# Routed tokens: running key-value sums, feed-forward and gating, added to the input

A Trainium2 kernel in Tile, and a series of changes to it. Each change is traced through the code, then its result is given.

A first part normalises token blocks, routes them to eight experts and stores running key-value sums, with PE, DVE and ScalarE held to program order. The second part takes the chosen tokens in `NP` = 2 passes, and each matrix product is done as seven quarter products, each operand split into a high and a low float32r part. Every step `n` runs `multiply(n)`, where a product is planned for it, and then its hooks in the order of `PHASES`, from `"load"` to `"raw"`. The five quarters in `raw` pass in turn between `left_weights` and `right_weights`, and `sp` gives row tiles from the slots of tag `"s4"`. Tile derives waits from the order in which the code reads and writes each tile.

## The inputs

The reference program's inputs, by name, type and shape:

~~~text
L0_attn_x: float32 [4, 1024, 1024]
L0_attn_Wq: float32 [1024, 1024]
L0_attn_bq: float32 [1024]
L0_attn_Wk: float32 [1024, 1024]
L0_attn_bk: float32 [1024]
L0_attn_Wv: float32 [1024, 1024]
L0_attn_bv: float32 [1024]
L0_attn_Wo: float32 [1024, 1024]
L0_attn_bo: float32 [1024]
L0_ffn_router_w: float32 [8, 1024]
L0_ffn_w1: float32 [4096, 1024]
L0_ffn_b1: float32 [4096]
L0_ffn_w2: float32 [1024, 4096]
L0_ffn_b2: float32 [1024]
~~~

## The kernel

This version passes the check below. Parts that the changes do not touch are left out, as marked.

~~~python
from contextlib import ExitStack
import concourse.bass as bass
import concourse.tile as tile
from concourse import mybir
from concourse._compat import with_exitstack
from concourse.masks import make_identity, make_upper_triangular
F32 = mybir.dt.float32
F32R = mybir.dt.float32r
BF16 = mybir.dt.bfloat16
I32 = mybir.dt.int32
AF = mybir.ActivationFunctionType
ALU = mybir.AluOpType
AX = mybir.AxisListType
PSUM = bass.MemoryType.PSUM
DRAM = bass.MemoryType.DRAM
P = 128
NT = 4096
D = 1024
NF = 4096
NE = 8
CAP = 256
NSEL = NE * CAP
HEAD = NSEL + CAP
L = 1024
BT = 512
NJ = BT // P
DC = D // P
NQ = 4
SQ = 32
NA = P // SQ
FQ = D // NA
NB = BT // SQ
KC = 2
NK = DC // KC
NC = NT // P
EPS = 1e-5
NXIN = 4
TP = 2 * BT
NP = NSEL // TP
AHEAD = 3
@with_exitstack
def tile_first_tokens(
    ctx: ExitStack,
    tc: tile.TileContext,
    x: bass.AP,
# ... lines 46 to 57 left out
):
    nc = tc.nc
    cp = ctx.enter_context(tc.tile_pool(name="const", bufs=1))
    dp = ctx.enter_context(tc.tile_pool(name="dp", bufs=1, space=DRAM))
    big = ctx.enter_context(tc.tile_pool(name="big", bufs=2))
    early = ctx.enter_context(tc.tile_pool(name="early", bufs=1))
    ht = early.tile([P, 4, BT], F32, name="ht")
    first = ctx.enter_context(ExitStack())
    gone = ctx.enter_context(ExitStack())
    kp = first.enter_context(tc.tile_pool(name="kp", bufs=1))
    wp = first.enter_context(tc.tile_pool(name="wp", bufs=AHEAD))
    tp = first.enter_context(tc.tile_pool(name="tp", bufs=2))
    xp = gone.enter_context(tc.tile_pool(name="xp", bufs=2, side="right"))
    wrp = gone.enter_context(tc.tile_pool(name="wrp", bufs=AHEAD, side="right"))
    trp = first.enter_context(tc.tile_pool(name="trp", bufs=2, space=PSUM))
    mmp = first.enter_context(tc.tile_pool(name="mmp", bufs=4, space=PSUM))
    xnd = dp.tile([nt, D], F32, name="xnd")
    kvs = dp.tile([nt, D], F32, name="kvs")
    lst = dp.tile([nt, 2], I32, name="lst")
    xtd = [dp.tile([7 * P, 2 * 4 * BT], F32, name=f"xtd_{p}") for p in range(NP)]
    ident = kp.tile([P, P], F32, name="ident")
    make_identity(nc, ident)
    tri = kp.tile([P, P], BF16, name="tri")
    make_upper_triangular(nc, tri, val=1.0, diag=True)
    ones_b = kp.tile([P, P], BF16, name="ones_b")
    nc.gpsimd.memset(ones_b, 1.0)
    ones = kp.tile([P, BT], F32, name="ones")
    nc.gpsimd.memset(ones, 1.0)
    mhalf = kp.tile([P, 1], F32, name="mhalf")
    nc.gpsimd.memset(mhalf, -0.5)
    acol = cp.tile([P, 1], F32, name="acol")
    for a in range(NA):
        nc.gpsimd.memset(acol[a * SQ : (a + 1) * SQ], float(a))
    ssum = kp.tile([2 * NE, NE], F32, name="ssum")
    nc.gpsimd.tensor_tensor(
        ssum, ident[: 2 * NE, 0:NE], ident[: 2 * NE, NE : 2 * NE], ALU.add
    )
    x0 = big.tile([P, 2, NJ, D], F32, tag="xt", name="x0")
    for j in range(NJ):
        nc.sync.dma_start(x0[:, 0, j], x[j * P : (j + 1) * P, :])
    lg = kp.tile([P, NE, NC], F32, name="lg")
    carry = kp.tile([P, 6 * DC], F32, name="carry")[:, :DC]
    def load_piece(src, n):
        wr = wrp.tile([P, DC, P], F32, tag="wr", name=f"wr_{n}")
        nc.sync.dma_start(wr, src)
        return wr
    def split_piece(pool, wr, n):
        ws = pool.tile([P, 2, DC, P], F32R, tag="ws", name=f"ws_{n}")
        split((ws[:, 0], ws[:, 1]), wr)
        return ws
    class Stream:
        def __init__(self, pool, ahead, srcs, name):
            self.pool, self.ahead, self.srcs, self.name = pool, ahead, srcs, name
            self.loaded, self.split, self.used = [], [], 0
        def load(self, upto):
            while len(self.loaded) < min(upto, len(self.srcs)):
                n = f"{self.name}{len(self.loaded)}"
                self.loaded.append(load_piece(self.srcs[len(self.loaded)], n))
        def prepare(self, upto):
            while len(self.split) < min(upto, len(self.srcs)):
                j = len(self.split)
                self.load(j + 1)
                self.split.append(split_piece(self.pool, self.loaded[j], f"{self.name}{j}"))
        def next(self, ahead=None):
            i = self.used
            self.used += 1
            self.prepare(i + (ahead or self.ahead))
            self.load(i + 2 * self.ahead - 1)
            return self.split[i]
    def products(ps, ws, mv, c0=0, c1=BT):
        for k in range(DC):
            nc.tensor.matmul(ps, ws[:, 0, k], mv[:, 0, k, c0:c1], start=k == 0, stop=False)
            nc.tensor.matmul(ps, ws[:, 0, k], mv[:, 1, k, c0:c1], start=False, stop=False)
            nc.tensor.matmul(ps, ws[:, 1, k], mv[:, 0, k, c0:c1], start=False, stop=k == DC - 1)
    def split(dst, src):
        nc.scalar.copy(dst[0], src)
        nc.vector.tensor_tensor(dst[1], src, dst[0].bitcast(F32), ALU.subtract)
    def apart(ins, group):
        tc.declare_no_dep(ins.ins, group=group, reason="rows of their own")
        tc.add_to_no_dep_group(group, ins.ins)
    tasks = []
    def put(items, at=0, every=1):
        for i, stages in enumerate(items):
            for k, stage in enumerate(stages, at + i * every):
                while len(tasks) <= k:
                    tasks.append([])
                if stage:
                    tasks[k].append(stage)
    def step():
        if tasks:
            for t in tasks.pop(0):
                t()
    def finish():
        while tasks:
            step()
    def moments(xin, n):
        st = tp.tile([P, 2, 6], F32, tag="st", name=f"st_{n}")
        for h in range(2):
            nc.vector.bn_stats(st[:, h], xin[:, h * 512 : (h + 1) * 512])
        mv = tp.tile([P, 2], F32, tag="mv", bufs=3, name=f"mv_{n}")
        nc.vector.bn_aggr(mv, st)
        ve = tp.tile([P, 1], F32, tag="ve", bufs=3, name=f"ve_{n}")
        nc.vector.tensor_scalar(ve, mv[:, 1:2], EPS, None, ALU.add)
        r = tp.tile([P, 1], F32, tag="r", bufs=3, name=f"r_{n}")
        nc.gpsimd.tensor_tensor(r, ve, mhalf, ALU.pow)
        return mv, ve, r
    def normed(xin, mv, ve, r, n, xn=None):
        t = tp.tile([P, 1], F32, tag="nt", name=f"nt_{n}")
# ... lines 166 to 168 left out
        if xn is None:
            xn = xp.tile([P, D], F32, tag="xn", name=f"xn_{n}")
# ... lines 171 to 179 left out
    def part_of(t, a):
        return t[a * SQ : (a + 1) * SQ]
    in_order = [False]
    def in_turn(ins):
        if not in_order[0]:
            tc.keep_in_program_order(ins)
    def turned(dst, g):
        t = nc.vector.transpose(
            dst.rearrange("p c (b j) -> p b c j", j=SQ),
            g.rearrange("p (b c i) -> p b c i", b=NA, i=SQ),
        )
        in_turn(t)
    def columns(xt, c0, c1):
        w = xt.shape[-1]
        return slice(c0 % w, c0 % w + c1 - c0)
    def into_xt(xt, j, pt):
        cols = columns(xt, j * P, (j + 1) * P)
        split((xt[:, 0, :, cols], xt[:, 1, :, cols]), pt)
    def turn_rows(xt, j, g, n):
        pt = trp.tile([P, DC, P], F32, tag="tr", name=f"pt_{n}")
        turned(pt, g)
        into_xt(xt, j, pt)
    def by_chunk(t, order):
        return t.rearrange(f"p ({order} i) -> p a c i", a=NA, c=DC)
    def first_items(xt):
        def item(j):
            t = {}
            xj, nj = x0[:, 0, j], x0[:, 1, j]
            def stats():
                t["m"] = moments(xj, f"0_{j}")
            def turn():
                pt = trp.tile([P, DC, P], F32, tag="tr", name=f"pt_0_{j}")
                for c in range(DC):
                    nc.tensor.transpose(pt[:, c], nj[:, c * P : (c + 1) * P], ident)
                into_xt(xt, j, pt)
            def norm():
                normed(by_chunk(xj, "a c"), *t["m"], f"0_{j}", by_chunk(nj, "c a"))
            return stats, norm, turn
        return [item(j) for j in range(NJ)]
    def prep_item(xt, b, j, store):
# ... lines 220 to 222 left out
        def rows_in():
            t["x"] = xp.tile([P, D], F32, tag="xin", bufs=NXIN, name=f"xin_{n}")
            nc.sync.dma_start(t["x"], x[r0 : r0 + P, :])
        def stats():
            if store:
                nc.sync.dma_start(out[r0 : r0 + P, :], t["x"])
            t["m"] = moments(t["x"], n)
        def norm():
            t["n"] = normed(t["x"], *t["m"], n)
        def norm_out():
            nc.sync.dma_start(xnd[r0 : r0 + P, :], t["n"])
        def norm_in():
            g = xp.tile([P, D], F32, tag="xin", bufs=NXIN, name=f"xg_{n}")
            for a, src in enumerate(by_quarter(xnd, r0, NA)):
                nc.sync.dma_start(part_of(g, a).rearrange("p (b f) -> p b f", b=NA), src)
            t["g"] = g
# ... lines 239 to 242 left out
    def router(xt, b, j0, j1):
        w = (j1 - j0) * P
        cols = columns(xt, j0 * P, j1 * P)
        pl = mmp.tile([P, BT], F32, tag="mm", name=f"pl_{b}_{j0}")[:, :w]
# ... lines 247 to 252 left out
        lt = tp.tile([2 * NE, BT], F32, tag="t512", bufs=5, name=f"lt_{b}_{j0}")
        nc.scalar.copy(lt[:, :w], pl[: 2 * NE])
        def total():
            pr = mmp.tile([P, NJ, NE], F32, tag="mm", name=f"pr_{b}_{j0}")
# ... lines 257 to 263 left out
    def router_item(xt, b, j0=0, j1=NJ):
        t = {}
        def logits():
            t["total"] = router(xt, b, j0, j1)
        return [logits, lambda: t["total"]()]
    def put_block(xt, b, at, j0=0, j1=NJ, store=True):
        for j, k in zip(range(j0, j1), at):
            put([prep_item(xt, b, j, store)], k)
        put([router_item(xt, b, j0, j1)], at[j1 - j0 - 1] + 8)
    def elu1(ps, bcol, n, w):
        kb = tp.tile([P, BT], F32, tag="t512", bufs=5, name=f"kb_{n}")[:, :w]
        nc.scalar.activation(kb, ps, AF.Identity, bias=bcol)
        ex = tp.tile([P, BT], F32, tag="t512", bufs=5, name=f"ex_{n}")[:, :w]
# ... lines 277 to 281 left out
    stores = []
    def store_sums(**queue):
        while stores:
            stores.pop(0)(**queue)
    class Part:
        def __init__(self, xt, b, c0=0, c1=BT):
            self.xt, self.b, self.c0, self.c1 = xt, b, c0, c1
            self.w, self.r0 = c1 - c0, b * BT + c0
            self.x0 = columns(xt, c0, c1).start
            self.nb = self.w // SQ
        def chunk(self, e):
            self.n = f"{self.b}_{self.c0}_{e}"
            self.ps = [
                mmp.tile([P, BT], F32, tag="mm", name=f"p{a}_{self.n}")[:, : self.w]
                for a in "kv"
            ]
        def products(self, i, ws, c0=0, c1=None):
            c1 = self.w if c1 is None else c1
            products(self.ps[i][:, c0:c1], ws, self.xt, self.x0 + c0, self.x0 + c1)
        def keys(self, e):
            self.ph = elu1(self.ps[0], bk[:, e : e + 1], self.n, self.w)
        def sums(self, e, end=False):
            ph, w, r0 = self.ph, self.w, self.r0
            nc.vector.scalar_tensor_tensor(
                ph, self.ps[1], bv[:, e : e + 1], ph, ALU.add, ALU.mult
            )
            ks = tp.tile([P, BT], F32, tag="t512", bufs=5, name=f"ks_{self.n}")[:, :w]
            nc.vector.tensor_tensor_scan(
                ks, ones[:, :w], ph, 0.0 if r0 % L == 0 else carry[:, e : e + 1],
                ALU.mult, ALU.add,
            )
            nc.vector.tensor_copy(carry[:, e : e + 1], ks[:, w - 1 : w])
            h, c = divmod(e, DC // 2)
            if c == 0:
                tag, bufs, nb = ("ke", 1, self.nb) if end else ("kr", 2, NB)
                self.rows = kq.tile(
                    [P, nb, DC // 2, SQ], F32, tag=tag, bufs=bufs, name=f"kr_{self.n}"
                )
            nc.vector.transpose(
                self.rows[:, : self.nb, c], ks.rearrange("p (b j) -> p b j", j=SQ)
            )
            if c == DC // 2 - 1:
                def store(t=self.rows[:, : self.nb], queue=nc.scalar):
                    for a, dst in enumerate(by_quarter(kvs, r0, self.nb, h * FQ // 2, FQ // 2)):
                        queue.dma_start(dst, part_of(t, a).rearrange("p b c i -> p b (c i)"))
                stores.append(store)
# ... lines 328 to 357 left out
    def routing(rp, ncol):
        def t3(name, dt=F32):
            return rp.tile([P, NE, ncol], dt, name=f"{name}_{ncol}")
        def t2(name, dt=F32):
            return rp.tile([P, ncol], dt, name=f"{name}_{ncol}")
        def over_e(a):
            return a.rearrange("p e c -> p c e")
        def wide(a):
            return a.unsqueeze(1).to_broadcast([P, NE, ncol])
# ... lines 367 to 372 left out
        oh = rp.tile([P, NE, 2, ncol], BF16, name=f"oh_{ncol}")
        ohf = oh.rearrange("p e k c -> p (e k c)")
        keep_on = rp.tile([P, NE, 2 * ncol], F32, name=f"keep_on_{ncol}")
        rank = t3("rank")
        work = rp.tile([P, NE, 2, ncol], F32, name=f"work_{ncol}")
        row = rp.tile([P, ncol, 2], I32, name=f"row_{ncol}")
# ... lines 379 to 409 left out
        def places():
            pp = mmp.tile([P, 512], F32, tag="mm", name=f"pp_{ncol}")[:, :w]
            nc.tensor.matmul(pp, tri, ohf, start=True, stop=True)
            pa = mmp.tile([P, 512], F32, tag="mm", name=f"pa_{ncol}")[:, :w]
            nc.tensor.matmul(pa, ones_b, ohf, start=True, stop=True)
            cnt = rp.tile([P, NE], F32, name=f"cnt_{ncol}")
# ... lines 416 to 419 left out
            inc = rp.tile([P, w], F32, name=f"inc_{ncol}")
# ... lines 421 to 435 left out
        def slots():
            p2 = mmp.tile([P, 2, ncol], F32, tag="mm", name=f"p2_{ncol}")
# ... lines 438 to 461 left out
    def new_xt(n):
        return big.tile([P, 2, DC, BT], F32R, tag="xt", name=f"xt_{n}")
    class Slots:
        def __init__(self, s):
            self.s = s
            self.it = cp.tile([P, NJ, 2], I32, name=f"it_{s}")
            self.half = cp.tile([P, 2, NJ], I32, name=f"half_{s}")
            self.raw = cp.tile([P, NB, 1], I32, name=f"raw_{s}")
            self.at = cp.tile([P, NB, 1], I32, name=f"at_{s}")
            self.eighth = cp.tile([P, 2, NB], I32, name=f"eighth_{s}")
        def places(self):
# ... lines 473 to 482 left out
            )
        def load(self):
            rows_ap = lst[self.s * BT : (self.s + 1) * BT, :]
            in_turn(nc.gpsimd.dma_start(self.it, rows_ap.rearrange("(j p) w -> p j w", p=P)))
            for h in range(2):
                nc.gpsimd.tensor_scalar(
                    self.eighth[:, h], self.at[:, :, 0], 2.0, float(h), ALU.mult, ALU.add
                )
                nc.gpsimd.tensor_scalar(
                    self.half[:, h], self.it[:, :, 0], 2.0, float(h), ALU.mult, ALU.add
                )
        def weight(self, j):
            return self.it.bitcast(F32)[:, j, 1:2]
        def quarters(self, g, src, j):
            for b in range(NA):
                gather(
                    g[:, b * FQ : (b + 1) * FQ],
                    src.rearrange("n (a f) -> (n a) f", a=NA),
                    self.at[:, j * NA + b],
                )
        def eighths(self, g, src, h, j):
            for b in range(NA):
# ... lines 505 to 508 left out
                )
    def gather(dst, src, idx):
        in_turn(
            nc.gpsimd.indirect_dma_start(
                out=dst,
                out_offset=None,
                in_=src,
                in_offset=bass.IndirectOffsetOnAxis(ap=idx, axis=0),
            )
        )
    def xprep_items(p, buf):
        def item(j):
            g, v = {}, {}
            def fetch():
                for i in range(2):
                    g[i] = buf(f"g{p}_{j}_{i}")
                    slots[2 * p + i].quarters(g[i], xnd, j)
            def turn():
                for i in range(2):
                    r = buf(f"x{p}_{j}_{i}")
                    turned(r.rearrange("p (c t) -> p c t", c=DC), g[i])
                    v[0, i], v[1, i] = r[:, :BT], r[:, BT:]
            def out_of(i, src):
                o = buf(f"o{p}_{j}_{i}")
                oh = o.bitcast(F32R).rearrange("p (u h k t) -> h p u k t", u=2, h=2, k=2)
                split((oh[0], oh[1]), src.rearrange("p (u k t) -> p u k t", u=2, k=2))
                dst = xtd[p].rearrange("(i p) (s t) -> i p s t", i=7, s=8)[i - 1]
                nc.gpsimd.dma_start(
                    dst[:, :, j * P : (j + 1) * P], o.rearrange("p (s t) -> p s t", s=8)
                )
            def plain(i):
                out_of(i, v[i - 1, 0])
            def sums():
                t = one(f"t{p}_{j}")
                v["t1"], v["t2"] = t[:, :BT], t[:, BT:]
                nc.vector.tensor_tensor(v["t1"], v[0, 1], v[0, 0], ALU.subtract)
                nc.vector.tensor_tensor(v["t2"], v[1, 1], v["t1"], ALU.subtract)
                out_of(6, v["t2"])
            def sum7():
                nc.vector.tensor_tensor(v[0, 1], v[1, 1], v[0, 1], ALU.subtract)
                out_of(7, v[0, 1])
            def sum4():
                nc.vector.tensor_tensor(v[1, 0], v[1, 0], v["t2"], ALU.subtract)
                out_of(4, v[1, 0])
            return (
                fetch, turn, lambda: plain(1), lambda: plain(2), sums, sum7,
                lambda: out_of(5, v["t1"]), sum4, lambda: out_of(3, v[1, 1]),
            )
        return [item(j) for j in range(NJ)]
    def kv_srcs(blocks):
        return [w[e] for _ in range(blocks) for e in range(DC) for w in (wk, wv)]
    nhead = nt // BT
    chead = nt % BT
    srcs = kv_srcs(nhead)
    stream = Stream(wp, AHEAD, srcs, "w")
    stream.load(2)
    bs = cp.tile([P, 3 * DC + NF // P], F32, name="bs")
    nc.sync.dma_start(bs, bias)
    bq, bk, bv = (bs[:, i * DC : (i + 1) * DC] for i in range(3))
    b1 = bs[:, 3 * DC :]
    rw_raw = kp.tile([P, DC, NE], F32, name="rw_raw")
    nc.sync.dma_start(rw_raw, rw)
    rws = kp.tile([P, DC, 2 * NE], F32R, name="rws")
    def store_x0():
        for j in range(NJ):
            nc.sync.dma_start(out[j * P : (j + 1) * P, :], x0[:, 0, j])
    def store_n0(j):
        xn = xp.tile([P, D], F32, tag="xn", name=f"n0_{j}")
        nc.vector.tensor_copy(by_chunk(xn, "a c"), by_chunk(x0[:, 1, j], "c a"))
        nc.sync.dma_start(xnd[j * P : (j + 1) * P, :], xn)
    order = {mybir.EngineType.PE, mybir.EngineType.DVE, mybir.EngineType.Activation}
    kq = first.enter_context(tc.tile_pool(name="kq", bufs=2))
    slots = [Slots(s) for s in range(NSEL // BT)]
    def chosen_items():
        def item(i, j):
            g = xp.tile([P, D], F32, tag="xin", bufs=NXIN, name=f"gx_{i}_{j}")
            def turn():
                turned(
                    work[:, 2 * i : 2 * i + 2, :, j * P : (j + 1) * P].rearrange(
                        "p h c t -> p (h c) t"
                    ),
                    g,
                )
            slots[i].quarters(g, xnd, j)
            return turn
        return [lambda i=i, j=j: item(i, j) for i in range(2) for j in range(NJ)]
    def chosen_sums():
        nc.vector.tensor_tensor(work[:, 2], work[:, 3], work[:, 2], ALU.subtract)
        nc.vector.tensor_tensor(ht, work[:, 2], work[:, 0], ALU.add)
    def left_quarter(dst, src, i, j, queue=nc.sync, **how):
        queue.dma_start(
            dst.rearrange("p m (k f) -> p m k f", k=4),
            src[4 * i : 4 * i + 4, :, 4 * j : 4 * j + 4].rearrange("m p k f -> p m k f"),
            **how,
        )
    later = {}
    uid = [0]
    def name(n):
        uid[0] += 1
        return f"{n}_{uid[0]}"
    class Unit:
        def __init__(self, side, i):
# ... lines 611 to 613 left out
            if self.t is None:
                pool = later["fu" if place < 2 else "fp"]
                self.t = pool.tile([P, 2, 2 * BT], F32R, tag=tag, name=name(side))
        def cast(self, src):
            self.src = src
            shape = dict(a=src.shape[1])
            self.parts = [self.t[:, h].rearrange("p (a f) -> p a f", **shape) for h in range(2)]
            nc.scalar.copy(self.parts[0], src)
        def low(self):
            nc.vector.tensor_tensor(
                self.parts[1], self.src, self.parts[0].bitcast(F32), ALU.subtract
            )
    def by_chunks(t):
        return [t[:, 2 * u : 2 * u + 2] for u in range(2)]
    def by_blocks(t):
        return [t[:, :, u * 2 * P : (u + 1) * 2 * P] for u in range(2)]
    raw = [early.tile([P, 4, BT], F32, name=f"raw_{i}") for i in range(2)]
    begun = {"a": [], "b": []}
    def room_for_units():
        gone.close()
        later["fu"] = ctx.enter_context(
            tc.tile_pool(name="fu", bufs=1, side="right", reuse_waits="tile")
        )
# ... lines 637 to 644 left out
    with tc.manual_schedule(engines=order), tc.tile_pool(name="rp", bufs=1) as rp:
# ... lines 646 to 653 left out
        def router_weights():
            split((rws[:, :, 0:NE], rws[:, :, NE : 2 * NE]), rw_raw)
        xh = None
        for b in range(nhead):
# ... lines 658 to 662 left out
            if b < nhead - 1:
                nxt = new_xt(f"{b + 1}")
                put_block(nxt, b + 1, (0, 1, 2, 4) if b == nhead - 2 else (0, 2, 4, 6))
            if b == nhead - 3 and chead:
                xh = kp.tile([P, 2, DC, BT // 2], F32R, name="xh")
                put_block(xh, nhead, (8, 10), 0, chead // P)
            if b == nhead - 2:
                route = routing(rp, nt // P)
                put([[route[0]]])
                put([[f] for f in route[1:4]], at=14)
                put([[route[4]]], at=16)
                put([[sl.places] for sl in slots[:2]], at=17)
            if b == nhead - 1:
                if chead:
# ... lines 677 to 683 left out
                work = big.tile([P, 4, NK, BT], F32, tag="xt", name="work")
                turns = []
                half = 2 // len(parts)
                put([[lambda f=f: turns.append(f())] for f in chosen_items()], at=10 // half)
                for at in (16, 18, 19, 20, 22, 23, 25, 26):
                    put([[lambda: turns.pop(0)()]], at=at // half)
                put([[chosen_sums]], at=27 // half)
                put([[sl.places] for sl in slots[2:]], at=28 // half)
                put([[sl.load] for sl in slots], at=28 // half)
                put([[lambda i=i: left_quarter(raw[i], w1, i, 0)] for i in range(2)])
            kv_block(parts, stream, list(turn[2:]) if b == 0 else [], b == nhead - 1)
            if b < nhead - 1:
                xt = nxt
        finish()
    store_sums()
    first.close()
    fp = ctx.enter_context(tc.tile_pool(name="fp", bufs=1, reuse_waits="tile"))
    later["fp"] = fp
    fp.tile([P, 2 * P], F32, name="room")
    later["row"] = fp.tile([P, D], F32, tag="row", name="row")
    later.update(
        (f"{side}2", fp.tile([P, 2, 2 * BT], F32R, tag=f"{side}2", name=f"{side}2"))
        for side in "ab"
    )
    fps = ctx.enter_context(tc.tile_pool(name="fps", bufs=2, space=PSUM, reuse_waits="tile"))
    bq1, nbq = (cp.tile([P, DC], F32, name=n) for n in ("bq1", "nbq"))
    nc.gpsimd.tensor_scalar(bq1, bq, 1.0, None, ALU.add)
    nc.gpsimd.tensor_scalar(nbq, bq, -1.0, None, ALU.mult)
    PHASES = ("load", "pre", "cast0", "evac", "low0", "add", "cast1", "low1", "post", "raw")
    hooks = {}
    plan = []
    def on(n, phase, f):
        hooks.setdefault((n, phase), []).append(f)
    def quarter(n, pool=fp):
        return pool.tile([P, 4, BT], F32, name=n)
    y0 = quarter("y0")
    last_raw = quarter("raw_4")
    raw += [quarter(f"raw_{i}") for i in range(2, 4)] + [last_raw]
    sp = ctx.enter_context(tc.tile_pool(name="sp", bufs=8, reuse_waits="tile"))
    hid = big.tile([P, 4, NK, BT], F32, tag="xt", name="hid")
    hq = {(i, j): hid[:, 2 * i + j] for i in range(2) for j in range(2)}
    hq["t"] = ht
    yq = {(i, j): work[:, 2 * i + j] for i in range(2) for j in range(2)}
    yq[0] = y0
    def one(n):
        t = later.pop("row", None)
        return fp.tile([P, D], F32, tag="row", name=name(n)) if t is None else t
    def small(n):
        return sp.tile([P, D], F32, tag="s4", name=name(n))
    def sub(dst, a, b):
        nc.vector.tensor_tensor(dst, a, b, ALU.subtract)
    def plus(dst, a, b):
        nc.vector.tensor_tensor(dst, a, b, ALU.add)
    def whole(t):
        return t.rearrange("p a f -> p (a f)")
    def of_chunks(t):
        v = t.rearrange("p h (k f) -> p h k f", k=2)
        return lambda h, k, m: v[:, h, k, m * P : (m + 1) * P]
    def of_blocks(t):
        v = t.rearrange("p h (m k f) -> p h m k f", m=4, k=2)
        return lambda h, k, m: v[:, h, m, k]
    def all_chunks(t):
        v = t.rearrange("p h (k f) -> p h k f", k=2)
        return lambda h, k: v[:, h, k]
    def built(n, side, src, halves, view):
        units = plan_at(n)[side]
        plan_at(n)[side + "view"] = view
        if n == 1:
            units.update(enumerate(begun[side]))
            return
        for u in range(2):
            def cast(u=u):
                x = Unit(side, 2 * n + u)
                x.cast(halves(src())[u])
                units[u] = x
            on(n - 1, f"cast{u}", cast)
            on(n - 1, f"low{u}", lambda u=u: units[u].low())
    def fetched(n, p, i):
        units = plan_at(n)["b"]
        def load():
            src = tokens(p, i)
            for u in range(2):
                x = units[u] = Unit("b", 2 * n + u)
                nc.sync.dma_start(flat(x), src[u])
        on(n - 1, "load", load)
        plan_at(n)["bview"] = all_chunks
    def tokens(p, i):
        return xtd[p].rearrange("(i p) (u f) -> i u p f", i=7, u=2)[i - 1]
    def flat(x):
        return x.t.bitcast(F32).rearrange("p h f -> p (h f)")
    def plan_at(n):
        while len(plan) < n:
            plan.append({"a": {}, "b": {}})
        return plan[n - 1]
    def multiply(n):
        s = plan_at(n)
        if s["first"]:
            s["ps"][0] = fps.tile([P, 4, BT], F32, tag="ps", bufs=2, name=name("ps"))
# ... lines 782 to 785 left out
        for u, m in order_of:
            a, b = s["aview"](s["a"][u].t), s["bview"](s["b"][u].t)
            for k in range(2):
                for i, (h, l) in enumerate(((0, 0), (0, 1), (1, 0))):
                    nc.tensor.matmul(
                        ps[:, m],
# ... lines 792 to 797 left out
    ROWS = (1, 6, 2, 7, 5, 4, 3)
    COLS = (1, 2, 6, 5, 7, 3, 4)
    def chains(n0, order, groups):
        where = {i: [None] for g in groups for i in g[:1]}
        for g in groups:
            for i in g:
                k = order.index(i)
                plan_at(n0 + 1 + k).update(first=i == g[0], ps=where[g[0]])
    def left_weights(n0, src, view=None):
        q = dict(zip(((0, 0), (1, 0), "t", (1, 1), (0, 1)), raw))
        raw[:] = (q[k] for k in ((0, 0), (1, 0), "t", (1, 1), (0, 1)))
        def load(*keys):
            for key in keys:
                left_quarter(q[key], src, *key)
        if n0:
            on(n0 - 4, "raw", lambda: load((0, 0)))
            on(n0 - 3, "raw", lambda: load((1, 0)))
        on(n0 - 2, "raw", lambda: left_quarter(q["t"], src, 1, 0))
        on(
            n0 - 1, "load",
            lambda: left_quarter(q["t"], src, 1, 1, nc.gpsimd, accum_op=ALU.add),
        )
        on(n0 - 1, "raw", lambda: load((0, 1)))
        on(n0, "raw", lambda: load((1, 1)))
        on(n0, "add", lambda: sub(q[1, 0], q[0, 0], q[1, 0]))
        on(n0 + 1, "pre", lambda: sub(q[0, 0], q["t"], q[0, 0]))
        on(n0 + 3, "add", lambda: sub(q[0, 1], q[0, 1], q[0, 0]))
        for k, key in enumerate(((0, 0), (0, 0), (0, 1), (1, 0), "t", (1, 1), (0, 1))):
            built(n0 + 1 + k, "a", lambda key=key: q[key], by_blocks, of_blocks)
    def right_weights(n0, src, ahead=0):
        q = dict(zip(((0, 0), (0, 1), (1, 1), "t", (1, 0)), raw))
        raw[:] = (q[k] for k in ("t", (0, 1), (0, 0), (1, 1), (1, 0)))
        def load(*keys):
            for i, j in keys:
                nc.sync.dma_start(
                    q[i, j].rearrange("p (a k) f -> p a (k f)", a=2),
                    src[j, 2 * i : 2 * i + 2].rearrange("a p k f -> p a (k f)"),
                )
        on(n0 - 4, "raw", lambda: load((0, 0), (0, 1)))
        on(n0 - 3, "raw", lambda: load((1, 1)))
        on(n0 - 1, "raw", lambda: load((1, 0)))
        def t1():
            sub(q["t"], q[0, 1], q[0, 0])
            sub(q[0, 1], q[1, 1], q[0, 1])
        on(n0 - 1 - ahead, "post" if ahead else "add", t1)
        on(n0, "post", lambda: sub(q[0, 0], q[1, 1], q["t"]))
        on(n0 + 5, "add", lambda: sub(q[1, 0], q[1, 0], q[0, 0]))
        for k, key in enumerate(((0, 0), (1, 0), (0, 0), "t", (0, 1), (1, 1), (1, 0))):
            built(n0 + 1 + k, "b", lambda key=key: q[key], by_chunks, all_chunks)
    def left_tokens(n0, h):
        on(n0 + 1, "post", lambda: plus(h["t"], h[0, 1], h[1, 1]))
        on(n0 + 2, "pre", lambda: sub(h[0, 1], h[0, 0], h[0, 1]))
        on(n0 + 2, "pre", lambda: sub(h[0, 0], h["t"], h[0, 0]))
        on(n0 + 4, "add", lambda: sub(h[1, 0], h[1, 0], h[0, 0]))
        for k, key in enumerate(((0, 0), (1, 0), (0, 0), "t", (0, 1), (1, 0), (1, 1))):
            built(n0 + 1 + k, "a", lambda key=key: h[key], by_chunks, of_chunks)
    def right_tokens(n0, p):
        if n0:
            for k, i in enumerate(ROWS):
                fetched(n0 + 1 + k, p, i)
            return
# ... lines 859 to 863 left out
        for k, i in enumerate(ROWS):
            built(1 + k, "b", lambda i=i: t2 if i == 6 else x[keys[i]], by_chunks, all_chunks)
            def keep(k=k, i=i):
                for u in range(2):
                    nc.sync.dma_start(tokens(p, i)[u], flat(plan_at(1 + k)["b"][u]))
            on(k + 1, "raw", keep)
    def features(n0, p, src, act, then=None):
        h = dict(hq)
        left_weights(n0, src)
        right_tokens(n0, p)
        chains(n0, ROWS, ((1, 2), (6, 7, 4), (5, 3)))
        ps = {k: plan_at(n0 + k)["ps"] for k in range(1, 8)}
        def e1():
            nc.scalar.copy(whole(h[1, 0]), whole(ps[1][0]))
        def more(k, key, base):
            plus(h[key], ps[k][0], h[base])
        def c11():
            act(h[0, 0], ps[3][0], 0, 0)
        def last(k, key, base):
            more(k, key, base)
            act(h[key], h[key], *key)
        if then:
            for k, key, src in (
                (4, (0, 0), ps[3]), (6, (1, 1), None), (7, (1, 0), None), (8, (0, 1), None)
            ):
                on(
                    n0 + k, "add" if src else "post",
                    lambda key=key, src=src: then(h[key], src[0] if src else h[key], *key),
                )
        on(n0 + 2, "evac", e1)
        on(n0 + 3, "evac", lambda: more(2, (0, 1), (1, 0)))
        on(n0 + 4, "evac", c11)
        on(n0 + 5, "evac", lambda: more(4, (1, 1), (1, 0)))
        on(n0 + 6, "evac", lambda: last(5, (1, 1), (1, 1)))
        on(n0 + 7, "evac", lambda: last(6, (1, 0), (1, 0)))
        on(n0 + 8, "evac", lambda: last(7, (0, 1), (0, 1)))
        return h
    def over_blocks(row):
        return row.unsqueeze(1).to_broadcast([P, 4, BT])
    def hidden(n0, p, s):
        def act(dst, src, i, j):
            for m in range(4):
                fc = s * DC + i * 4 + m
                nc.scalar.activation(dst[:, m], src[:, m], AF.Gelu, bias=b1[:, fc : fc + 1])
        return features(n0, p, w1[s * DC : (s + 1) * DC], act)
    def outputs(n0, h, src, ahead=0):
        left_tokens(n0, h)
        right_weights(n0, src, ahead)
        chains(n0, COLS, ((1,), (2,), (6, 7, 4), (5, 3)))
        return {k: plan_at(n0 + k)["ps"] for k in range(1, 8)}
    def ffn_out(n0, h, s, y):
        ps = outputs(n0, h, w2[s])
        new = list(yq) if s == 0 else []
        def first(k, key, j):
            new.remove(key)
            if j is None:
                nc.scalar.copy(whole(y[key]), whole(ps[k][0]))
            else:
                plus(y[key], ps[k][0], over_blocks(y["b"][:, j * BT : (j + 1) * BT]))
        def add(k, key, j):
            if key in new:
                first(k, key, j)
            else:
                plus(y[key], ps[k][0], y[key])
        if s == 0:
            def row():
                y["b"] = one("b2")
                nc.gpsimd.dma_start(y["b"], rows[0:1, :].broadcast_to([P, D]))
            on(n0, "load", row)
        for k, key, j in (
            (1, 0, None), (2, (0, 0), 0), (3, (0, 1), 1), (4, (1, 1), 1), (5, (1, 1), 1),
            (6, (0, 1), 1), (7, (1, 0), 0),
        ):
            on(n0 + k + 1, "evac", lambda k=k, key=key, j=j: add(k, key, j))
    def queries(n0, p):
        kvt = {}
        def fetch(i, j):
            g = kvt["g", i, j] = [small("gk") for _ in range(2)]
            for jj in range(4):
                slots[2 * p + j].eighths(
                    g[jj // 2][:, jj % 2 * BT : (jj % 2 + 1) * BT], kvs, i, jj
                )
        def turn(i, j):
            t = kvt[i, j] = []
            for half in range(2):
                t.append(small("kv"))
                for jj in range(2):
                    turned(
                        t[half].rearrange("p (c f) -> p c f", c=4)[:, :, jj * P : (jj + 1) * P],
                        kvt["g", i, j][half][:, jj * BT : (jj + 1) * BT],
                    )
        def act(dst, src, i, j):
            if dst is src:
                r = [small("ex") for _ in range(2)]
                r = [r[m // 2][:, m % 2 * BT : (m % 2 + 1) * BT] for m in range(4)]
            else:
                r = [dst[:, m] for m in range(4)]
            kvt["r", i, j] = r
            for m in range(4):
                e = 4 * i + m
                nc.scalar.activation(r[m], src[:, m], AF.Relu, bias=nbq[:, e : e + 1], scale=-1.0)
                nc.scalar.activation(r[m], r[m], AF.Exp, scale=-1.0)
        def then(dst, src, i, j):
            for m in range(4):
                e = 4 * i + m
                nc.vector.scalar_tensor_tensor(
                    dst[:, m], src[:, m], bq1[:, e : e + 1], kvt["r", i, j][m], ALU.add, ALU.max
                )
            for half in range(2):
                c = dst[:, :, half * 2 * P : (half + 1) * 2 * P]
                nc.vector.scalar_tensor_tensor(
                    c, c, (D // 16) ** -0.5,
                    kvt[i, j][half].rearrange("p (c f) -> p c f", c=4), ALU.mult, ALU.mult,
                )
        h = features(n0, p, wq, act, then)
        for k, d, key in (
            (-14, 2, (0, 0)), (-12, 2, (1, 1)), (-6, 3, (1, 0)), (1, 3, (0, 1))
        ):
            on(n0 + k, "load", lambda key=key: fetch(*key))
            on(n0 + k + d, "post", lambda key=key: turn(*key))
        return h
    def finals(n0, y, p):
        def total(key):
            plus(y[key], y[key], y[0])
        for k, key in ((2, (0, 0)), (2, (1, 1)), (2, (0, 1)), (4, (1, 0))):
            on(n0 + k, "add", lambda key=key: total(key))
        def silu(key):
            for m in range(4):
                nc.scalar.activation(
                    y[key][:, m], y[key][:, m], AF.Silu, scale=slots[2 * p + key[0]].weight(m)
                )
        for k, key in ((2, (0, 0)), (2, (1, 1)), (3, (0, 1)), (3, (1, 0))):
            on(n0 + 7 + k, "post", lambda key=key: silu(key))
    def result(n0, h, y, p):
        ps = outputs(n0, h, wo[0], 1)
        c = {}
        def row():
            c["b"] = one("bo")
            nc.gpsimd.dma_start(c["b"], rows[1:2, :].broadcast_to([P, D]))
        on(n0, "load", row)
        def pair(t):
            return [x.rearrange("p (m f) -> p m f", m=2) for x in t]
        def e1():
            c[1] = pair([small("e1") for _ in range(2)])
            for half in range(2):
                src = ps[1][0][:, 2 * half : 2 * half + 2]
                plus(c[1][half], src, c["b"][:, BT:].unsqueeze(1).to_broadcast([P, 2, BT]))
            c[0] = y[0]
            plus(c[0], ps[1][0], over_blocks(c["b"][:, :BT]))
        def done(key, parts):
            i, j = key
            for m in range(4):
                src = parts(m)
                apart(
                    nc.gpsimd.indirect_dma_start(
                        out=out.rearrange("n (a f) -> (n a) f", a=2),
                        out_offset=bass.IndirectOffsetOnAxis(
                            ap=slots[2 * p + i].half[:, j, m : m + 1], axis=0
                        ),
                        in_=src,
                        in_offset=None,
                        compute_op=ALU.add,
                    ),
                    "out",
                )
        def c11():
            t = pair([small("c11") for _ in range(2)])
            for half in range(2):
                v = slice(2 * half, 2 * half + 2)
                plus(t[half], ps[2][0][:, v], c[0][:, v])
                nc.vector.tensor_tensor(t[half], t[half], y[0, 0][:, v], ALU.mult)
            done((0, 0), lambda m: t[m // 2][:, m % 2])
        def more(k, key):
            c[key] = h["t" if key == (0, 1) else (0, 1)]
            for half in range(2):
                v = slice(2 * half, 2 * half + 2)
                plus(c[key][:, v], ps[k][0][:, v], c[1][half])
        def last(k, key, base):
            rows_of = range(4) if n0 + k == len(plan) else [slice(0, 4)]
            for v in rows_of:
                plus(c[base][:, v], ps[k][0][:, v], c[base][:, v])
                nc.vector.tensor_tensor(c[base][:, v], c[base][:, v], y[key][:, v], ALU.mult)
            done(key, lambda m: c[base][:, m])
# ... lines 1047 to 1052 left out
        on(n0 + 8, "evac", lambda: last(7, (1, 0), 0))
    n0 = 0
    for p in range(NP):
        y = dict(yq)
        if p + 1 < NP:
            prep = xprep_items(p + 1, small)
            ats = ((0, 2, 2, 2, 2, 3, 3, 3, 4), (2, 4, 4, 5, 4, 5, 5, 6, 6))
            for j, (s, at) in enumerate((s, at) for s in (1, 2) for at in ats):
                for k, (d, f) in enumerate(zip(at, prep[j])):
                    on(n0 + 14 * s + d, "post" if k else "load", f)
        for s in range(NQ):
            h = hidden(n0, p, s)
            ffn_out(n0 + 7, h, s, y)
            n0 += 14
# ... lines 1067 to 1071 left out
    with tc.manual_schedule(engines=order | {mybir.EngineType.SP}):
        for n in range(-4, n0 + 2):
            if 1 <= n <= n0:
                multiply(n)
            for phase in PHASES:
                for f in hooks.pop((n, phase), []):
                    f()
        assert not hooks
@with_exitstack
def kernel_body(ctx: ExitStack, tc: tile.TileContext, *args: bass.AP):
    nc = tc.nc
    ip = ctx.enter_context(tc.tile_pool(name="ip", bufs=1))
    leasti = ip.tile([P, 1], I32, name="leasti")
# ... lines 1085 to 1088 left out
_INS = ["x", "wq", "wk", "wv", "w1", "w2", "wo", "rw", "bias", "rows"]
def _laid_out(**a):
    import numpy as np
    def pieces(w):
        o = w.shape[0]
        w = w.reshape(o // P, P, NA, DC, SQ).transpose(0, 2, 4, 3, 1)
        return np.ascontiguousarray(w).reshape(o // P, P, DC, P)
    def columns(b):
        return b.reshape(-1, P).T
    def row_pieces(w):
        o, i = w.shape
        w = w.T.reshape(i // D, NK, KC, P, 2, D // 2)
        return np.ascontiguousarray(w.transpose(0, 4, 1, 3, 2, 5)).reshape(
            i // D, 2, NK, P, DC, P
        )
# ... lines 1104 to 1122 left out
def kernel(**inputs):
# ... lines 1124 to 1128 left out
    args = [
        nc.dram_tensor(
# ... lines 1131 to 1134 left out
    out = nc.dram_tensor("out_0", (NT, D), F32, kind="ExternalOutput").ap()
# ... lines 1136 to 1140 left out
~~~

## The check

Each version is built for the chip and then run in the instruction-level simulator with its race detector on. The run must end, and the outputs must be finite and agree with the reference within bounds. A version can fail by a data race (a PSUM bank conflict among them), a semaphore race, a deadlock, NaN or inf, wrong values, a read of memory that it has not written, or a refusal by the build. The simulator fills memory that was never written with NaN and refuses most reads of bytes that still belong to an earlier tile. Tile gives a tile its slot at its first write; tiles of one tag take their slots in the order in which the code first writes them, while other ready work may be reordered; a deadlock over slots is found when the kernel is built.

## Change 1, to the kernel above

~~~diff
--- before.py
+++ after.py
@@ -74,7 +74,7 @@
     xnd = dp.tile([nt, D], F32, name="xnd")
     kvs = dp.tile([nt, D], F32, name="kvs")
     lst = dp.tile([nt, 2], I32, name="lst")
-    xtd = [dp.tile([7 * P, 2 * 4 * BT], F32, name=f"xtd_{p}") for p in range(NP)]
+    xtd = [dp.tile([7 * 2 * P, 4 * BT], F32, name=f"xtd_{p}") for p in range(NP)]
     ident = kp.tile([P, P], F32, name="ident")
     make_identity(nc, ident)
     tri = kp.tile([P, P], BF16, name="tri")
@@ -532,28 +532,27 @@
                 o = buf(f"o{p}_{j}_{i}")
                 oh = o.bitcast(F32R).rearrange("p (u h k t) -> h p u k t", u=2, h=2, k=2)
                 split((oh[0], oh[1]), src.rearrange("p (u k t) -> p u k t", u=2, k=2))
-                dst = xtd[p].rearrange("(i p) (s t) -> i p s t", i=7, s=8)[i - 1]
-                nc.gpsimd.dma_start(
-                    dst[:, :, j * P : (j + 1) * P], o.rearrange("p (s t) -> p s t", s=8)
-                )
-            def plain(i):
-                out_of(i, v[i - 1, 0])
+                dst = xtd[p].rearrange("(i u p) (s t) -> i u p s t", i=7, u=2, s=4)[i - 1]
+                for u, ou in enumerate(o.rearrange("p (u s t) -> u p s t", u=2, s=4)):
+                    nc.gpsimd.dma_start(dst[u, :, :, j * P : (j + 1) * P], ou)
+            def plain():
+                out_of(1, v[0, 0])
+                out_of(2, v[1, 0])
             def sums():
-                t = one(f"t{p}_{j}")
+                t = buf(f"t{p}_{j}")
                 v["t1"], v["t2"] = t[:, :BT], t[:, BT:]
                 nc.vector.tensor_tensor(v["t1"], v[0, 1], v[0, 0], ALU.subtract)
                 nc.vector.tensor_tensor(v["t2"], v[1, 1], v["t1"], ALU.subtract)
                 out_of(6, v["t2"])
-            def sum7():
+            def sums2():
                 nc.vector.tensor_tensor(v[0, 1], v[1, 1], v[0, 1], ALU.subtract)
+                nc.vector.tensor_tensor(v[1, 0], v[1, 0], v["t2"], ALU.subtract)
                 out_of(7, v[0, 1])
-            def sum4():
-                nc.vector.tensor_tensor(v[1, 0], v[1, 0], v["t2"], ALU.subtract)
+                out_of(5, v["t1"])
+            def rest():
                 out_of(4, v[1, 0])
-            return (
-                fetch, turn, lambda: plain(1), lambda: plain(2), sums, sum7,
-                lambda: out_of(5, v["t1"]), sum4, lambda: out_of(3, v[1, 1]),
-            )
+                out_of(3, v[1, 1])
+            return fetch, turn, plain, sums, sums2, rest
         return [item(j) for j in range(NJ)]
     def kv_srcs(blocks):
         return [w[e] for _ in range(blocks) for e in range(DC) for w in (wk, wv)]
@@ -695,12 +694,12 @@
             if b < nhead - 1:
                 xt = nxt
         finish()
-    store_sums()
+    store_sums(queue=nc.gpsimd)
     first.close()
     fp = ctx.enter_context(tc.tile_pool(name="fp", bufs=1, reuse_waits="tile"))
     later["fp"] = fp
     fp.tile([P, 2 * P], F32, name="room")
-    later["row"] = fp.tile([P, D], F32, tag="row", name="row")
+    brow = fp.tile([P, D], F32, name="brow")
     later.update(
         (f"{side}2", fp.tile([P, 2, 2 * BT], F32R, tag=f"{side}2", name=f"{side}2"))
         for side in "ab"
@@ -725,9 +724,6 @@
     hq["t"] = ht
     yq = {(i, j): work[:, 2 * i + j] for i in range(2) for j in range(2)}
     yq[0] = y0
-    def one(n):
-        t = later.pop("row", None)
-        return fp.tile([P, D], F32, tag="row", name=name(n)) if t is None else t
     def small(n):
         return sp.tile([P, D], F32, tag="s4", name=name(n))
     def sub(dst, a, b):
@@ -768,7 +764,7 @@
         on(n - 1, "load", load)
         plan_at(n)["bview"] = all_chunks
     def tokens(p, i):
-        return xtd[p].rearrange("(i p) (u f) -> i u p f", i=7, u=2)[i - 1]
+        return xtd[p].rearrange("(i u p) f -> i u p f", i=7, u=2)[i - 1]
     def flat(x):
         return x.t.bitcast(F32).rearrange("p h f -> p (h f)")
     def plan_at(n):
@@ -804,7 +800,7 @@
                 k = order.index(i)
                 plan_at(n0 + 1 + k).update(first=i == g[0], ps=where[g[0]])
     def left_weights(n0, src, view=None):
-        q = dict(zip(((0, 0), (1, 0), "t", (1, 1), (0, 1)), raw))
+        q = dict(zip(((0, 0), (1, 0), (1, 1), "t", (0, 1)), raw))
         raw[:] = (q[k] for k in ((0, 0), (1, 0), "t", (1, 1), (0, 1)))
         def load(*keys):
             for key in keys:
@@ -812,17 +808,13 @@
         if n0:
             on(n0 - 4, "raw", lambda: load((0, 0)))
             on(n0 - 3, "raw", lambda: load((1, 0)))
-        on(n0 - 2, "raw", lambda: left_quarter(q["t"], src, 1, 0))
-        on(
-            n0 - 1, "load",
-            lambda: left_quarter(q["t"], src, 1, 1, nc.gpsimd, accum_op=ALU.add),
-        )
+        on(max(n0 - 2, -1), "raw", lambda: load((1, 1)))
         on(n0 - 1, "raw", lambda: load((0, 1)))
-        on(n0, "raw", lambda: load((1, 1)))
-        on(n0, "add", lambda: sub(q[1, 0], q[0, 0], q[1, 0]))
-        on(n0 + 1, "pre", lambda: sub(q[0, 0], q["t"], q[0, 0]))
+        on(n0, "add", lambda: sub(q["t"], q[0, 0], q[1, 0]))
+        on(n0 + 1, "pre", lambda: plus(q[1, 0], q[1, 0], q[1, 1]))
+        on(n0 + 1, "pre", lambda: sub(q[0, 0], q[1, 0], q[0, 0]))
         on(n0 + 3, "add", lambda: sub(q[0, 1], q[0, 1], q[0, 0]))
-        for k, key in enumerate(((0, 0), (0, 0), (0, 1), (1, 0), "t", (1, 1), (0, 1))):
+        for k, key in enumerate(((0, 0), (0, 0), (0, 1), "t", (1, 0), (1, 1), (0, 1))):
             built(n0 + 1 + k, "a", lambda key=key: q[key], by_blocks, of_blocks)
     def right_weights(n0, src, ahead=0):
         q = dict(zip(((0, 0), (0, 1), (1, 1), "t", (1, 0)), raw))
@@ -927,7 +919,7 @@
                 plus(y[key], ps[k][0], y[key])
         if s == 0:
             def row():
-                y["b"] = one("b2")
+                y["b"] = brow
                 nc.gpsimd.dma_start(y["b"], rows[0:1, :].broadcast_to([P, D]))
             on(n0, "load", row)
         for k, key, j in (
@@ -998,7 +990,7 @@
         ps = outputs(n0, h, wo[0], 1)
         c = {}
         def row():
-            c["b"] = one("bo")
+            c["b"] = brow
             nc.gpsimd.dma_start(c["b"], rows[1:2, :].broadcast_to([P, D]))
         on(n0, "load", row)
         def pair(t):
@@ -1056,8 +1048,9 @@
         y = dict(yq)
         if p + 1 < NP:
             prep = xprep_items(p + 1, small)
-            ats = ((0, 2, 2, 2, 2, 3, 3, 3, 4), (2, 4, 4, 5, 4, 5, 5, 6, 6))
-            for j, (s, at) in enumerate((s, at) for s in (1, 2) for at in ats):
+            for j, (s, at) in enumerate(
+                ((s, at) for s in (1, 2) for at in ((0, 2, 2, 2, 3, 4), (2, 4, 4, 5, 5, 6)))
+            ):
                 for k, (d, f) in enumerate(zip(at, prep[j])):
                     on(n0 + 14 * s + d, "post" if k else "load", f)
         for s in range(NQ):
~~~

The change splits `xtd` by half, groups the stages of `xprep_items` with their sums in `small` tiles, keeps both bias rows in `brow`, and forms the sums in `left_weights` without an accumulating DMA. Two things are to be checked: whether the eight slots of `sp` suffice for a preparation item's tiles, and whether each quarter passed on through `raw` is cast before `right_weights` loads over it.

An item asks `buf` for two tiles in `fetch`, two in `turn`, one for `t`, and one in each of seven `out_of` calls. Step 2 of a stage is the fullest. Item 1 fetches two tiles in `"load"`, and `"post"` runs item 0's `turn`, `plain` and `sums`. That leaves two gathers, two turned tiles, `t` and three `o` tiles, eight in all. Each `o` leaves after its own two stores, so eight slots are enough.

`left_weights` now lists `"t"` for k = 3 and `(1, 0)` for k = 4, and `built` casts entry k on step n0 + k. The sum in `q[1, 0]` is thus read on n0 + 4. The `raw[:]` line still passes `(1, 0)` on second. `right_weights` names the second tile `(0, 1)` and loads it on its own `n0 - 4`, `"raw"`.

With `ffn_out(n0 + 7, h, s, y)` the first stage loads that tile on step 3 and casts it on step 4. The cast splits a quarter of `w2`. Product 5 multiplies it, and feature quarters `(1, 1)` and `(0, 1)` come out finite but wrong.

Verdict: it gives wrong values.

Result: the version gave wrong values.

~~~text
output 0 (4, 1024, 1024): relative error 7.522e-01 (under 2e-2 is asked for); farthest at (0, 1002, 39): 9.404126167297363 for -25.532434463500977
~~~

## Change 2, to the kernel above

~~~diff
--- before.py
+++ after.py
@@ -74,7 +74,7 @@
     xnd = dp.tile([nt, D], F32, name="xnd")
     kvs = dp.tile([nt, D], F32, name="kvs")
     lst = dp.tile([nt, 2], I32, name="lst")
-    xtd = [dp.tile([7 * P, 2 * 4 * BT], F32, name=f"xtd_{p}") for p in range(NP)]
+    xtd = [dp.tile([7 * 2 * P, 4 * BT], F32, name=f"xtd_{p}") for p in range(NP)]
     ident = kp.tile([P, P], F32, name="ident")
     make_identity(nc, ident)
     tri = kp.tile([P, P], BF16, name="tri")
@@ -532,28 +532,27 @@
                 o = buf(f"o{p}_{j}_{i}")
                 oh = o.bitcast(F32R).rearrange("p (u h k t) -> h p u k t", u=2, h=2, k=2)
                 split((oh[0], oh[1]), src.rearrange("p (u k t) -> p u k t", u=2, k=2))
-                dst = xtd[p].rearrange("(i p) (s t) -> i p s t", i=7, s=8)[i - 1]
-                nc.gpsimd.dma_start(
-                    dst[:, :, j * P : (j + 1) * P], o.rearrange("p (s t) -> p s t", s=8)
-                )
-            def plain(i):
-                out_of(i, v[i - 1, 0])
+                dst = xtd[p].rearrange("(i u p) (s t) -> i u p s t", i=7, u=2, s=4)[i - 1]
+                for u, ou in enumerate(o.rearrange("p (u s t) -> u p s t", u=2, s=4)):
+                    nc.gpsimd.dma_start(dst[u, :, :, j * P : (j + 1) * P], ou)
+            def plain():
+                out_of(1, v[0, 0])
+                out_of(2, v[1, 0])
             def sums():
-                t = one(f"t{p}_{j}")
+                t = buf(f"t{p}_{j}")
                 v["t1"], v["t2"] = t[:, :BT], t[:, BT:]
                 nc.vector.tensor_tensor(v["t1"], v[0, 1], v[0, 0], ALU.subtract)
                 nc.vector.tensor_tensor(v["t2"], v[1, 1], v["t1"], ALU.subtract)
                 out_of(6, v["t2"])
-            def sum7():
+            def sums2():
                 nc.vector.tensor_tensor(v[0, 1], v[1, 1], v[0, 1], ALU.subtract)
+                nc.vector.tensor_tensor(v[1, 0], v[1, 0], v["t2"], ALU.subtract)
                 out_of(7, v[0, 1])
-            def sum4():
-                nc.vector.tensor_tensor(v[1, 0], v[1, 0], v["t2"], ALU.subtract)
+                out_of(5, v["t1"])
+            def rest():
                 out_of(4, v[1, 0])
-            return (
-                fetch, turn, lambda: plain(1), lambda: plain(2), sums, sum7,
-                lambda: out_of(5, v["t1"]), sum4, lambda: out_of(3, v[1, 1]),
-            )
+                out_of(3, v[1, 1])
+            return fetch, turn, plain, sums, sums2, rest
         return [item(j) for j in range(NJ)]
     def kv_srcs(blocks):
         return [w[e] for _ in range(blocks) for e in range(DC) for w in (wk, wv)]
@@ -695,12 +694,12 @@
             if b < nhead - 1:
                 xt = nxt
         finish()
-    store_sums()
+    store_sums(queue=nc.gpsimd)
     first.close()
     fp = ctx.enter_context(tc.tile_pool(name="fp", bufs=1, reuse_waits="tile"))
     later["fp"] = fp
     fp.tile([P, 2 * P], F32, name="room")
-    later["row"] = fp.tile([P, D], F32, tag="row", name="row")
+    brow = fp.tile([P, D], F32, name="brow")
     later.update(
         (f"{side}2", fp.tile([P, 2, 2 * BT], F32R, tag=f"{side}2", name=f"{side}2"))
         for side in "ab"
@@ -725,9 +724,6 @@
     hq["t"] = ht
     yq = {(i, j): work[:, 2 * i + j] for i in range(2) for j in range(2)}
     yq[0] = y0
-    def one(n):
-        t = later.pop("row", None)
-        return fp.tile([P, D], F32, tag="row", name=name(n)) if t is None else t
     def small(n):
         return sp.tile([P, D], F32, tag="s4", name=name(n))
     def sub(dst, a, b):
@@ -768,7 +764,7 @@
         on(n - 1, "load", load)
         plan_at(n)["bview"] = all_chunks
     def tokens(p, i):
-        return xtd[p].rearrange("(i p) (u f) -> i u p f", i=7, u=2)[i - 1]
+        return xtd[p].rearrange("(i u p) f -> i u p f", i=7, u=2)[i - 1]
     def flat(x):
         return x.t.bitcast(F32).rearrange("p h f -> p (h f)")
     def plan_at(n):
@@ -804,7 +800,7 @@
                 k = order.index(i)
                 plan_at(n0 + 1 + k).update(first=i == g[0], ps=where[g[0]])
     def left_weights(n0, src, view=None):
-        q = dict(zip(((0, 0), (1, 0), "t", (1, 1), (0, 1)), raw))
+        q = dict(zip(((0, 0), (1, 0), (1, 1), "t", (0, 1)), raw))
         raw[:] = (q[k] for k in ((0, 0), (1, 0), "t", (1, 1), (0, 1)))
         def load(*keys):
             for key in keys:
@@ -927,7 +923,7 @@
                 plus(y[key], ps[k][0], y[key])
         if s == 0:
             def row():
-                y["b"] = one("b2")
+                y["b"] = small("b2")
                 nc.gpsimd.dma_start(y["b"], rows[0:1, :].broadcast_to([P, D]))
             on(n0, "load", row)
         for k, key, j in (
@@ -998,7 +994,7 @@
         ps = outputs(n0, h, wo[0], 1)
         c = {}
         def row():
-            c["b"] = one("bo")
+            c["b"] = brow
             nc.gpsimd.dma_start(c["b"], rows[1:2, :].broadcast_to([P, D]))
         on(n0, "load", row)
         def pair(t):
@@ -1056,8 +1052,9 @@
         y = dict(yq)
         if p + 1 < NP:
             prep = xprep_items(p + 1, small)
-            ats = ((0, 2, 2, 2, 2, 3, 3, 3, 4), (2, 4, 4, 5, 4, 5, 5, 6, 6))
-            for j, (s, at) in enumerate((s, at) for s in (1, 2) for at in ats):
+            for j, (s, at) in enumerate(
+                ((s, at) for s in (1, 2) for at in ((0, 2, 2, 2, 3, 4), (2, 4, 4, 5, 5, 6)))
+            ):
                 for k, (d, f) in enumerate(zip(at, prep[j])):
                     on(n0 + 14 * s + d, "post" if k else "load", f)
         for s in range(NQ):
~~~

The change splits `xtd` by half, groups the stages of `xprep_items`, takes its sums and the `b2` row from `small`, puts the `bo` row in `brow`, and swaps two quarters in `left_weights`. Two things are to be checked: whether the eight slots of `sp` cover the added tiles in first-write order, and whether the quarters now named `"t"` and `(1, 1)` are free when loaded.

The `b2` row is loaded on step 7 of a pass and last read by `first` on step 15, `"evac"`. Item 0 fetches two tiles on step 14, so three slots are held there. On step 16 item 1's two gathers, item 0's two turned tiles, `t` and three `o` tiles make eight, and each `o` leaves after its own stores. The last item ends on step 34. In `queries`, the fetch of `(0, 1)` also reaches eight: six `kv` and two `gk`. Its `turn` on n0 + 4, `"post"`, follows `then` for `(0, 0)`, which frees two in `"add"`.

`right_weights` passes its `(0, 0)` on third and its `(1, 1)` fourth. The third, now left `(1, 1)`, is last read on left step n0 - 2, `"add"`, and loaded on n0, `"raw"`. The fourth, now `"t"`, is cast on n0 - 2 and loaded in that step's `"raw"`, after `"low1"`. Going out, `"t"` is cast on n0 + 4 and reloaded in that step's `"raw"`. Left `(1, 1)` is cast on n0 + 5, and `t1` writes over it no earlier than that step's `"post"`.

Verdict: it passes the check.

Result: the version passed the check.

## Change 3, on top of change 2

~~~diff
--- before.py
+++ after.py
@@ -923,7 +923,7 @@
                 plus(y[key], ps[k][0], y[key])
         if s == 0:
             def row():
-                y["b"] = small("b2")
+                y["b"] = brow
                 nc.gpsimd.dma_start(y["b"], rows[0:1, :].broadcast_to([P, D]))
             on(n0, "load", row)
         for k, key, j in (
~~~

The change loads the `b2` bias row into the fixed tile `brow`, which already receives the `bo` row, instead of a `small` tile from `sp`. Two things are to be checked: whether each load into `brow` comes after the last read of the row before it, across stages and passes, and whether those gpsimd loads can wait for such reads without closing a cycle of waits.

`ffn_out` loads `b2` only when `s == 0`, on its own n0, which is step 7 of a pass. The row is read only by `first`, whose last entry `(7, (1, 0), 0)` runs on step 15, `"evac"`; in later stages `new` is empty. `result` loads `bo` after four stages of 14 steps. Its one printed reader is `e1`, which sets the `c[0]` that `last(7, (1, 0), 0)` needs on n0 + 8. The next pass needs plan entries beyond the seven of `result`, and its `b2` load is seven steps further on, at least 14 after the `bo` load. Each load therefore follows the last read of the row before it.

`brow` is one tile with its own name in `fp`, so no load waits for a rotating slot. A load waits for what used those bytes before it: the tiles of the first part, or the load and the reads of the row before. The reads are by `plus`, which is `nc.vector.tensor_tensor`. They need PSUM results and row data made earlier in the code, and nothing issued after the load. Tile turns each such write after a read into a wait that points backwards, so no circle can form. The change also takes one tile away from `sp`.

Verdict: it passes the check.

Result: the version passed the check.

## Change 4, on top of change 2

~~~diff
--- before.py
+++ after.py
@@ -696,14 +696,10 @@
         finish()
     store_sums(queue=nc.gpsimd)
     first.close()
+    sp = ctx.enter_context(tc.tile_pool(name="sp", bufs=9, reuse_waits="tile"))
+    sp.tile([P, 2 * P], F32, tag="room", bufs=1, name="room")
     fp = ctx.enter_context(tc.tile_pool(name="fp", bufs=1, reuse_waits="tile"))
     later["fp"] = fp
-    fp.tile([P, 2 * P], F32, name="room")
-    brow = fp.tile([P, D], F32, name="brow")
-    later.update(
-        (f"{side}2", fp.tile([P, 2, 2 * BT], F32R, tag=f"{side}2", name=f"{side}2"))
-        for side in "ab"
-    )
     fps = ctx.enter_context(tc.tile_pool(name="fps", bufs=2, space=PSUM, reuse_waits="tile"))
     bq1, nbq = (cp.tile([P, DC], F32, name=n) for n in ("bq1", "nbq"))
     nc.gpsimd.tensor_scalar(bq1, bq, 1.0, None, ALU.add)
@@ -715,15 +711,12 @@
         hooks.setdefault((n, phase), []).append(f)
     def quarter(n, pool=fp):
         return pool.tile([P, 4, BT], F32, name=n)
-    y0 = quarter("y0")
-    last_raw = quarter("raw_4")
-    raw += [quarter(f"raw_{i}") for i in range(2, 4)] + [last_raw]
-    sp = ctx.enter_context(tc.tile_pool(name="sp", bufs=8, reuse_waits="tile"))
+    raw += [quarter(f"raw_{i}") for i in range(2, 5)]
     hid = big.tile([P, 4, NK, BT], F32, tag="xt", name="hid")
     hq = {(i, j): hid[:, 2 * i + j] for i in range(2) for j in range(2)}
     hq["t"] = ht
     yq = {(i, j): work[:, 2 * i + j] for i in range(2) for j in range(2)}
-    yq[0] = y0
+    yq[0] = quarter("y0")
     def small(n):
         return sp.tile([P, D], F32, tag="s4", name=name(n))
     def sub(dst, a, b):
@@ -801,24 +794,20 @@
                 plan_at(n0 + 1 + k).update(first=i == g[0], ps=where[g[0]])
     def left_weights(n0, src, view=None):
         q = dict(zip(((0, 0), (1, 0), (1, 1), "t", (0, 1)), raw))
-        raw[:] = (q[k] for k in ((0, 0), (1, 0), "t", (1, 1), (0, 1)))
+        raw[:] = (q[k] for k in ((0, 0), "t", (1, 0), (1, 1), (0, 1)))
         def load(*keys):
             for key in keys:
                 left_quarter(q[key], src, *key)
         if n0:
             on(n0 - 4, "raw", lambda: load((0, 0)))
             on(n0 - 3, "raw", lambda: load((1, 0)))
-        on(n0 - 2, "raw", lambda: left_quarter(q["t"], src, 1, 0))
-        on(
-            n0 - 1, "load",
-            lambda: left_quarter(q["t"], src, 1, 1, nc.gpsimd, accum_op=ALU.add),
-        )
+        on(max(n0 - 2, -1), "raw", lambda: load((1, 1)))
         on(n0 - 1, "raw", lambda: load((0, 1)))
-        on(n0, "raw", lambda: load((1, 1)))
-        on(n0, "add", lambda: sub(q[1, 0], q[0, 0], q[1, 0]))
-        on(n0 + 1, "pre", lambda: sub(q[0, 0], q["t"], q[0, 0]))
+        on(n0, "add", lambda: sub(q["t"], q[0, 0], q[1, 0]))
+        on(n0 + 1, "pre", lambda: plus(q[1, 0], q[1, 0], q[1, 1]))
+        on(n0 + 1, "pre", lambda: sub(q[0, 0], q[1, 0], q[0, 0]))
         on(n0 + 3, "add", lambda: sub(q[0, 1], q[0, 1], q[0, 0]))
-        for k, key in enumerate(((0, 0), (0, 0), (0, 1), (1, 0), "t", (1, 1), (0, 1))):
+        for k, key in enumerate(((0, 0), (0, 0), (0, 1), "t", (1, 0), (1, 1), (0, 1))):
             built(n0 + 1 + k, "a", lambda key=key: q[key], by_blocks, of_blocks)
     def right_weights(n0, src, ahead=0):
         q = dict(zip(((0, 0), (0, 1), (1, 1), "t", (1, 0)), raw))
@@ -973,7 +962,7 @@
                 )
         h = features(n0, p, wq, act, then)
         for k, d, key in (
-            (-14, 2, (0, 0)), (-12, 2, (1, 1)), (-6, 3, (1, 0)), (1, 3, (0, 1))
+            (-14, 2, (0, 0)), (-12, 2, (1, 1)), (-6, 3, (1, 0)), (1, 2, (0, 1))
         ):
             on(n0 + k, "load", lambda key=key: fetch(*key))
             on(n0 + k + d, "post", lambda key=key: turn(*key))
@@ -994,7 +983,7 @@
         ps = outputs(n0, h, wo[0], 1)
         c = {}
         def row():
-            c["b"] = brow
+            c["b"] = small("bo")
             nc.gpsimd.dma_start(c["b"], rows[1:2, :].broadcast_to([P, D]))
         on(n0, "load", row)
         def pair(t):
~~~

The change opens `sp` with nine slots ahead of `fp`, takes the `bo` row from `small`, moves one `turn` a step earlier, and forms the sums in `left_weights` without an accumulating DMA. Two things are to be checked: whether nine slots suffice when that `turn` writes its `kv` tiles, and whether each quarter in the new `raw` order is cast before `right_weights` overwrites it.

The moved `turn` of `(0, 1)` runs on n0 + 3, `"post"`, of `queries`. By then the turns of `(0, 0)`, `(1, 1)` and `(1, 0)` hold six `kv` tiles, and the fetch on n0 + 1 holds two `gk`. `then` frees the first pair only on n0 + 4. The first new `kv` takes the ninth slot; its two transposes end the use of the first `gk`, and the second `kv` takes that slot. The `bo` row is not there yet, since `result` starts after the seven feature steps. On n0 + 6 six `kv` and two `ex` make eight, so nine slots suffice.

For `left_weights` the casts fall on n0 + k: `"t"` on n0 + 3, `(1, 0)` on n0 + 4, `(1, 1)` on n0 + 5, `(0, 1)` on n0 + 6. The new order makes `"t"` the right `(0, 1)`, loaded on n0 + 3, `"raw"`. `(1, 0)` becomes the right `(1, 1)`, loaded on n0 + 4, `"raw"`. `(1, 1)` becomes the target of `t1`, from n0 + 5, `"post"`, on. `(0, 1)` is reloaded on n0 + 6, `"raw"`. Each overwrite comes after `"low1"` of the casting step. Quarter `(0, 0)` is last read on n0 + 3, `"add"`, before its reload in that step's `"raw"`. Coming in, `(1, 1)` is loaded on n0 - 2, `"raw"`, after the right `(0, 0)` was last read in `"add"`.

Verdict: it passes the check.

Result: the version passed the check.
